# A change to a kernel

A Trainium2 kernel in raw Bass. Each change is traced through the code before it is run; then its result is given, and at the end why.

## The inputs

The reference program's inputs, by name, type and shape:

~~~text
x: float32 [4, 128, 512]
ctx_1024: float32 [4, 2048, 512]
L0_xattn_cos: float32 [2048, 32]
L0_xattn_sin: float32 [2048, 32]
L0_xattn_ln_lat_g: float32 [512]
L0_xattn_ln_lat_b: float32 [512]
L0_xattn_ln_ctx_g: float32 [512]
L0_xattn_ln_ctx_b: float32 [512]
L0_xattn_Wq: float32 [512, 1024]
L0_xattn_Wkv: float32 [512, 2048]
L0_xattn_Wo: float32 [1024, 512]
L0_xattn_bo: float32 [512]
L0_attn_qkv_w: float32 [512, 1536]
L0_attn_qkv_b: float32 [1536]
L0_attn_proj_w: float32 [512, 512]
L0_attn_proj_b: float32 [512]
L0_ffn_router_w: float32 [512, 8]
L0_ffn_sg: float32 [512, 512]
L0_ffn_su: float32 [512, 512]
L0_ffn_sd: float32 [512, 512]
L0_ffn_wg: float32 [8, 512, 512]
L0_ffn_wu: float32 [8, 512, 512]
L0_ffn_wd: float32 [8, 512, 512]
~~~

## The kernel

This version passes the check below. Parts that the changes do not touch are left out, as marked.

~~~python
from contextlib import ExitStack
import concourse.bass as bass
from concourse import mybir
from concourse.alu_op_type import AluOpType as ALU
F32 = mybir.dt.float32
F32R = mybir.dt.float32r
U32 = mybir.dt.uint32
I32 = mybir.dt.int32
ACT = mybir.ActivationFunctionType
AX_X = mybir.AxisListType.X
P = 128
BATCH = 4
QUERIES = 128
CTX = 2048
DIM = 512
KT = DIM // P
EPS = 1e-5
HEADS = 16
DHEAD = 64
HALF = DHEAD // 2
INNER = HEADS * DHEAD
CLIP = 11.0
SCALE = DHEAD ** -0.5
CHUNK = 512
ROW_TILES = CHUNK // P
CHUNKS = CTX // CHUNK
STEPS = 8
BSTEPS = STEPS * CHUNKS
PAIRS = HEADS // 2
# ... lines 30 to 32 left out
LHEADS = 16
# ... lines 34 to 36 left out
EXPERTS = 8
# ... lines 38 to 41 left out
TOKENS = BATCH * QUERIES
def wait(eng, sem, value):
    if isinstance(value, int) and value <= 0:
        return
    eng.wait_ge(sem, value)
def context_rows(nc, ctx, d, keep):
    def sb(name, shape, dt=F32):
        return ctx.enter_context(nc.sbuf_tensor(name, shape, dt))
    def sem(name):
        return ctx.enter_context(nc.semaphore(name))
# ... lines 52 to 61 left out
    r["x_lo"] = sb("x_lo", [P, 2, KT, CHUNK], F32R)
# ... lines 63 to 68 left out
    r["tr_ready"] = sem("tr_ready")
    r["full_ready"] = sem("full_ready")
    r["hi_ready"] = sem("hi_ready")
# ... lines 72 to 74 left out
    wait(sp, r["tr_ready"], tile - (ROW_TILES - 1))
# ... lines 76 to 97 left out
        tr = nc.tensor.transpose(r["ps_tr"][:, k, :], r["row_in"][:, slot, k * P:(k + 1) * P], r["ident"][:])
    tr.then_inc(r["tr_ready"], 1)
def scale_row_tile(nc, r, dve, tile, slot):
    wait(dve, r["tr_ready"], tile + 1)
# ... lines 102 to 111 left out
    wait(pool, r["hi_ready"], tile + 1)
    cols = slice(slot * P, (slot + 1) * P)
    nc.gpsimd.tensor_tensor(r["x_lo"][:, buf, :, cols], r["x_full"][:, slot % 2],
                            r["x_hi"][:, buf, :, cols].bitcast(F32), ALU.subtract).then_inc(r["lo_ready"], 1)
def load_angles(sp, d, keep, chunk, slot):
    for i, n in enumerate(("cos", "sin")):
        angles = bass.AP(d[n].tensor, chunk * CHUNK, [[CTX, HALF], [0, P // HALF], [1, CHUNK]])
        sp.dma_start(keep["angles"][:, slot, i, :], angles).then_inc(keep["angles_landed"][slot], 16)
def prepare(nc, d, keep, rows):
    with ExitStack() as ctx:
        def sb(name, shape, dt=F32):
            return ctx.enter_context(nc.sbuf_tensor(name, shape, dt))
        def sem(name):
            return ctx.enter_context(nc.semaphore(name))
# ... lines 126 to 137 left out
        ps = ctx.enter_context(nc.psum_tensor("a_ps", [P, 7, 512], F32))
        rows["ps_tr"] = ctx.enter_context(nc.psum_tensor("a_ps_tr", [P, KT, P], F32))
        x_landed = [sem(f"a_x_landed{i}") for i in range(BATCH)]
# ... lines 141 to 151 left out
        tr_ready = sem("a_tr_ready")
# ... lines 153 to 204 left out
                nc.gpsimd.tensor_tensor(piece("lo", n), w_raw[:, n % 2], piece("hi", n).bitcast(F32),
                                        ALU.subtract).then_inc(raw_lo, 1)
# ... lines 207 to 242 left out
            def link(ins):
                chain[0] += 1
                ins.then_inc(dve_step, 1)
                dve.wait_ge(dve_step, chain[0])
# ... lines 247 to 294 left out
        def _(pe):
# ... lines 296 to 299 left out
                    tr = nc.tensor.transpose(ps[:, b, t * P:(t + 1) * P], x_in[:, b, t * P:(t + 1) * P], keep["ident"][:])
# ... lines 301 to 303 left out
            for m in range(PAIRS):
                if m >= 7:
                    pe.wait_ge(q_lo, m - 6)
                for t in range(KT):
                    mm = nc.tensor.matmul(ps[:, q_bank(m), :], wq[:, t, m * P:(m + 1) * P], lat_t[:, t, :],
                                          start=(t == 0), stop=(t == KT - 1))
                mm.then_inc(q_ready, 1)
                if m < ROW_TILES:
                    transpose_row_tile(nc, rows, pe, m, m)
def attend(nc, d, keep, rows):
    with ExitStack() as ctx:
        def sb(name, shape, dt=F32):
            return ctx.enter_context(nc.sbuf_tensor(name, shape, dt))
        def psum(name, shape):
            return ctx.enter_context(nc.psum_tensor(name, shape, F32))
        def sem(name):
            return ctx.enter_context(nc.semaphore(name))
        wk_hi, wk_lo, wv_hi, wv_lo = (keep[n] for n in ("wk_hi", "wk_lo", "wv_hi", "wv_lo"))
        angles, v_hi = keep["angles"], keep["v_hi"]
        x_hi, x_lo = rows["x_hi"], rows["x_lo"]
        turned = [keep["turned"], sb("turned_odd", [P, 4, CHUNK])[:]]
        def parts_of(slot):
            a_cos, b_cos, b_sin, a_sin = (turned[slot][:, i, :] for i in range(4))
            return a_cos, b_cos, b_sin, a_sin
        def highs_of(slot):
            _, _, b_sin, a_sin = parts_of(slot)
# ... lines 330 to 332 left out
        queries = sb("queries", [P, QUERY_SLOTS, 2, 2, QUERIES], F32R)
        probs = sb("probs", [P, 2, 2, CHUNK])
        p_parts = sb("p_parts", [P, 2, 2, CHUNK], F32R)
# ... lines 336 to 341 stand in the diff
        ps_o = psum("ps_o", [P, 512])
# ... lines 343 to 348 stand in the diff
        k_ready = sem("k_ready")
        k_turned = sem("k_turned")
# ... lines 351 to 353 left out
        keys_landed = [sem(f"keys_landed{i}") for i in range(2)]
# ... lines 355 to 367 left out
        attn_stored = [sem(f"attn_stored{i}") for i in range(2)]
        STORES = PAIRS // 2
        ROWS_OF_BATCH = CTX // P
        GROUPS = BSTEPS // 2
# ... lines 372 to 402 left out
        def _(sp):
            def load_queries(b, pair):
                slot = pair % QUERY_SLOTS
                for side in range(2):
                    whose = d["q_scratch"][pair % PAIRS].rearrange("(j e) b c -> b e j c", j=2)[b + pair // BSTEPS]
                    there = queries[DHEAD * side:DHEAD * (side + 1), slot].rearrange("e j w n -> e j (w n)")
# ... lines 409 to 415 stand in the diff
                    whose = b + pair // BSTEPS
                    wait(sp, attn_ready, PAIRS * whose + (m + 1))
                    sp.dma_start(d["attn_scratch"][whose][:, m * P:(m + 1) * P], attn[:, m % 2, :]).then_inc(attn_stored[m % 2], 16)
                if t % 2 == 0:
# ... lines 420 to 422 left out
                    if tile is not None:
                        wait(sp, rows["tr_ready"], b * ROWS_OF_BATCH + (tile - 3))
                        slot = tile % ROW_TILES
                        sp.dma_start(rows["row_in"][:, slot, :],
                                     rows["source"][b * ROWS_OF_BATCH + tile]).then_inc(rows["row_landed"][slot], 16)
# ... lines 428 to 430 left out
                if t % STEPS == 2 and exists(b, t - 2 + STEPS):
                    wait(sp, k_turned, b * BSTEPS + t - 2)
                    load_angles(sp, d, keep, (t // STEPS + 1) % CHUNKS, (t // STEPS + 1) % 2)
                if t % 2 == 0 and exists(b, t - 2):
                    group = b * GROUPS + (t // 2 - 1)
                    slot = (t // 2 - 1) % 2
                    a_cos, b_cos, _, _ = parts_of(slot)
                    first_hi, second_hi = highs_of(slot)
                    parts = ((rope_hi, first_hi, 1), (rope_hi, second_hi, 2),
                             (rope_lo, a_cos, 1), (rope_lo, b_cos, 2))
                    for i, (made, part, n) in enumerate(parts):
# ... lines 442 to 456 stand in the diff
        @block.gpsimd
        def _(pool):
# ... lines 459 to 469 left out
            def step(b, t):
                low_probs(b, t - VALUE_LAG)
                clip(b, t - SCORE_LAG)
                if t % 2 == 0 and exists(b, t - 2):
                    group = b * GROUPS + (t // 2 - 1)
                    slot = (t // 2 - 1) % 2
                    a_cos, b_cos, _, _ = parts_of(slot)
# ... lines 477 to 482 left out
                if tile is not None:
                    row_tile_power(nc, rows, pool, b * ROWS_OF_BATCH + tile, tile % ROW_TILES)
                tile = row_tile_of(b, t - 2)
                if tile is not None:
                    row_tile_low(nc, rows, pool, b * ROWS_OF_BATCH + tile, tile // ROW_TILES % 2, tile % ROW_TILES)
# ... lines 488 to 493 stand in the diff
                    wait(act, probs_ready, b * BSTEPS + (pair + 1))
                    wait(act, o_ready, b * BSTEPS + pair)
                    for j in range(2):
                        nc.scalar.activation(p_parts[:, 0, j, :], probs[:, pair % 2, j, :], ACT.Copy).then_inc(p_hi_ready, 1)
                pair = t - SCORE_LAG
                if exists(b, pair):
                    wait(act, s_ready, b * BSTEPS + (pair + 1))
                    wait(act, p_lo_ready, b * (2 * BSTEPS) + (2 * pair - 2))
                    nc.scalar.activation(probs[:, pair % 2].rearrange("p j (i n) -> p (j i) n", n=P),
                                         ps_s[:, :, :, 1, :].rearrange("p j i n -> p (j i) n"),
                                         ACT.Copy).then_inc(s_copied, 1)
                if exists(b, t - 1):
                    p = (t - 1) % STEPS
                    wait(act, v_ready, b * BSTEPS + t)
                    half = p // ROW_TILES
                    used = t - 1 - p - STEPS + 4 * (half + 1)
                    wait(act, o_ready, b * BSTEPS + (max(used, 1) if t >= STEPS else used))
                    nc.scalar.activation(v_hi[:, p % ROW_TILES, 8 * half:8 * half + 8, 0:DHEAD],
                                         ps_v[:, (t - 1) % 2, :].rearrange("p (h e) -> p h e", e=DHEAD), ACT.Copy).then_inc(v_hi_ready, 1)
                group = b * GROUPS + (t // 2 - 1)
                def rope_high(n):
                    if t % 2 == 0 and exists(b, t - 2):
                        slot = (t // 2 - 1) % 2
# ... lines 517 to 522 stand in the diff
                    wait(act, rows["tr_ready"], whole + 1)
                    wait(act, rows["lo_ready"], whole - 1)
                    for k in range(KT):
                        out = nc.scalar.activation(rows["x_full"][:, tile % 2, k, :], rows["ps_tr"][:, k, :], ACT.Identity,
# ... lines 527 to 529 left out
                if exists(b, pair):
# ... lines 531 to 536 stand in the diff
                    row_tile_high(nc, rows, act, b * ROWS_OF_BATCH + tile, tile // ROW_TILES % 2, tile % ROW_TILES)
            run(act, step)
        @block.vector
        def _(dve):
            def rotate(b, t):
                if not exists(b, t):
                    return
                turn = t // STEPS % 2
                a_cos, b_cos, b_sin, a_sin = parts_of(t // 2 % 2)
                if t % STEPS == 0:
                    wait(dve, keep["angles_landed"][turn], 32 * (b * (CHUNKS // 2) + (t // STEPS // 2 + 1)))
                wait(dve, k_ready, b * BSTEPS + t + 1)
                if t % 2 == 0:
                    wait(dve, keys_landed[t // 2 % 2], 64 * (b * (GROUPS // 2) + t // 4))
                    nc.vector.tensor_tensor(a_cos, ps_k[:], angles[:, turn, 0, :], ALU.mult)
                    nc.vector.tensor_tensor(a_sin, ps_k[:], angles[:, turn, 1, :], ALU.mult).then_inc(k_turned, 1)
                else:
                    nc.vector.tensor_tensor(b_sin, ps_k[:], angles[:, turn, 1, :], ALU.mult)
                    nc.vector.tensor_tensor(b_cos, ps_k[:], angles[:, turn, 0, :], ALU.mult).then_inc(k_turned, 1)
            def combine(b, t, n):
                if t % 2 == 0 and exists(b, t - 2):
                    a_cos, b_cos, b_sin, a_sin = parts_of((t // 2 - 1) % 2)
                    wait(dve, k_turned, b * BSTEPS + t)
                    if n == 0:
                        nc.vector.tensor_tensor(a_cos, a_cos, b_sin, ALU.subtract).then_inc(rope_ready, 1)
                    else:
                        nc.vector.tensor_tensor(b_cos, b_cos, a_sin, ALU.add).then_inc(rope_ready, 1)
# ... lines 564 to 627 left out
        def _(pe):
# ... lines 629 to 642 left out
            def values(b, t, ks):
                if exists(b, t):
# ... lines 645 to 650 left out
                    for k in ks:
# ... lines 652 to 656 left out
                        mm = nc.tensor.matmul(out, x_lo[:, buf, k, cols], wv_hi[:, k, heads], start=False, stop=(k == KT - 1))
                    if ks[-1] == KT - 1:
                        mm.then_inc(v_ready, 1)
            def keys_of(b, t):
                if exists(b, t):
                    p = t % STEPS
                    buf = t // STEPS % 2
                    if p == 0:
                        wait(pe, rows["lo_ready"], b * ROWS_OF_BATCH + (t // STEPS + 1) * ROW_TILES)
                    wait(pe, k_turned, b * BSTEPS + t)
                    for k in range(KT):
                        cols = slice(p * P, (p + 1) * P)
                        nc.tensor.matmul(ps_k[:], wk_hi[:, k, cols], x_hi[:, buf, k, :], start=(k == 0), stop=False)
                        nc.tensor.matmul(ps_k[:], wk_hi[:, k, cols], x_lo[:, buf, k, :], start=False, stop=False)
                        mm = nc.tensor.matmul(ps_k[:], wk_lo[:, k, cols], x_hi[:, buf, k, :], start=False, stop=(k == KT - 1))
                    mm.then_inc(k_ready, 1)
            def turn_sums(b, pair):
                if ends_batch(b, pair):
                    wait(pe, o_added, b * BSTEPS + (pair + 1))
                    if exists(b, pair + 2):
                        wait(pe, s_taken, b * BSTEPS + (pair + 3))
                    for j in range(2):
                        tr = nc.tensor.transpose(turned_sums[:, j, :], acc[:, 2 * (pair % STEPS) + j, :],
                                                 keep["ident"][0:DHEAD + 1, 0:DHEAD + 1])
                    tr.then_inc(o_turned, 1)
            def weigh(b, pair):
                if exists(b, pair):
# ... lines 684 to 686 left out
                    if tile is not None:
                        wait(pe, rows["full_ready"], b * ROWS_OF_BATCH + tile + 1)
                    wait(pe, v_stored, b * BSTEPS + (pair - m + 4 * (m // 4 + 1)))
                    for j in range(2):
                        wait(pe, p_lo_ready, b * (2 * BSTEPS) + (2 * pair + j + 1))
                        for i in range(ROW_TILES):
                            cols = slice(i * P, (i + 1) * P)
                            nc.tensor.matmul(sums[:, j, :], v_hi[:, i, 2 * m + j, :], p_parts[:, 0, j, cols],
                                             start=(i == 0), stop=False)
                            nc.tensor.matmul(sums[0:DHEAD, j, :], v_lo[:, i, 2 * m + j, :], p_parts[:, 0, j, cols],
                                             start=False, stop=False)
# ... lines 698 to 705 stand in the diff
                    if exists(b, t - VALUE_LAG - 1):
                        wait(pe, o_added, b * BSTEPS + (t - VALUE_LAG))
                    transpose_row_tile(nc, rows, pe, b * ROWS_OF_BATCH + tile, tile % ROW_TILES)
                values(b, t, (2, 3))
# ... lines 710 to 715 stand in the diff
        def sb(name, shape, dt=F32):
            return ctx.enter_context(nc.sbuf_tensor(name, shape, dt))
        def sem(name):
            return ctx.enter_context(nc.semaphore(name))
        x3, xt_hi, xt_lo = (keep[n] for n in ("x3", "xt_hi", "xt_lo"))
# ... lines 721 to 729 stand in the diff
        proj_w = sb("proj_w", [P, KT, DIM])
        router_w = sb("router_w", [P, KT, EXPERTS])
        x_norm = keep["x_norm"]
# ... lines 733 to 740 left out
        half = sb("half", [P, BATCH, 2 * LHEADS])
        block_mask = sb("block_mask", [P, P])
        peak = sb("peak", [P, BATCH])
        squares = attn
        bo, proj_b = (sb(n, [P, DIM])[:] for n in ("bo", "proj_b"))
        out_t = keep["attn_early"].rearrange("p b (t n) -> p (b t) n", n=TOKENS)
        kv = attn_t[:, 0:KT, :]
# ... lines 748 to 764 stand in the diff
        norm_ready = sem("c_norm_ready")
        x_turned = sem("c_x_turned")
# ... lines 767 to 780 left out
        hi_ready = sem("c_hi_ready")
# ... lines 782 to 789 left out
        until_keys = {i: n + 1 for n, (i, j) in enumerate(products) if j == 1}
# ... lines 791 to 798 stand in the diff
            sp.dma_start(router_w[:], tiles("router_w")).then_inc(small_landed, 16)
            for j in range(3):
                sp.dma_start(keep["split_raw"][j], tiles("qkv_w")[:, :, j * DIM:(j + 1) * DIM]).then_inc(qkv_landed[j], 16)
            sp.dma_start(proj_w[:], tiles("proj_w")).then_inc(proj_landed, 16)
            for w in (GATE, UP, DOWN):
                sp.wait_ge(qkv_lo_ready, w + 1)
                sp.dma_start(keep["split_raw"][w], d[WEIGHTS[w]][0]).then_inc(keep["split_landed"][w], 16)
            sp.wait_ge(wo_done, BATCH)
            sp.dma_start(keep["split_raw"][3], d["gate"][1]).then_inc(keep["split_landed"][3], 16)
            sp.dma_start(keep["down_room"], d["down"][1]).then_inc(keep["down_landed"][0], 16)
# ... lines 809 to 812 left out
        def _(pool):
# ... lines 814 to 831 left out
            nc.gpsimd.affine_select(out=keep["below"][:], in_=keep["below"][:], compare_op=ALU.is_gt, fill=0.0,
                                    base=0, pattern=[[1, P]], channel_multiplier=-1).then_inc(const_ready, 1)
            def powers(n, b):
# ... lines 835 to 843 stand in the diff
                powers(BATCH + b, b)
        @block.scalar
        def _(act):
            def turned(out, bank, done):
                nc.scalar.activation(out, ps[:, bank, :].rearrange("p (t n) -> p t n", n=P), ACT.Copy).then_inc(done, 1)
# ... lines 849 to 872 stand in the diff
                act.wait_ge(x_turned, BATCH + b + 1)
                cols = slice(b * P, (b + 1) * P)
                turned(x_t[:, :, cols], b, x_t_ready)
                turned(xt_hi[:, :, cols], b, hi_ready)
        @block.vector
        def _(dve):
            chain = [0]
            def link(ins):
                chain[0] += 1
                ins.then_inc(dve_step, 1)
                dve.wait_ge(dve_step, chain[0])
            def variance(source, b):
                link(nc.vector.bn_stats(stats[:, b, :], source[:, b, :]))
                link(nc.vector.bn_aggr(mean_var[:, b, :], stats[:, b, :]))
                nc.vector.tensor_scalar(var_eps[:, b:b + 1], mean_var[:, b, 1:2], EPS, None, ALU.add).then_inc(var_ready, 1)
            def normalise(source, n, b):
                dve.wait_ge(rstd_ready, n + 1)
                nc.vector.tensor_scalar(x_norm[:, b, :], source[:, b, :], mean_var[:, b, 0:1],
                                        rstd[:, b:b + 1], ALU.subtract, ALU.mult).then_inc(norm_ready, 1)
            def split_low(w):
# ... lines 893 to 916 stand in the diff
                    nc.vector.tensor_tensor(qkv_lo[i], keep["split_raw"][i], qkv_hi[i].bitcast(F32),
                                            ALU.subtract).then_inc(qkv_lo_ready, 1)
                normalise(x_res, i, b)
# ... lines 920 to 926 stand in the diff
                heads = qkv[:, b, 0:2 * DIM].rearrange("p (h e) -> p h e", e=LD)
# ... lines 928 to 934 stand in the diff
                if j == 1:
                    dve.wait_ge(squares_ready, i + 1)
                    nc.vector.tensor_reduce(sums[:, b, :], squares[b].rearrange("p (h e) -> p h e", e=LD), AX_X,
                                            ALU.add).then_inc(sums_ready, 1)
                    if i >= 1:
                        unit(i - 1)
# ... lines 941 to 947 stand in the diff
            for b in range(BATCH):
                add = nc.vector.tensor_tensor(x_res[:, b, :], x_res[:, b, :], proj_b, ALU.add)
            link(add)
# ... lines 951 to 957 left out
            for b in range(BATCH):
                cols = slice(b * P, (b + 1) * P)
                dve.wait_ge(hi_ready, BATCH + b + 1)
# ... lines 961 to 968 left out
        def _(pe):
            def turn(out_bank, source, done):
# ... lines 971 to 997 stand in the diff
                for t in range(KT):
                    cols = slice(b * P, (b + 1) * P)
                    out = ps[:, n % 8, :]
                    nc.tensor.matmul(out, xt_hi[:, t, cols], qkv_hi[j][:, t, :], start=(t == 0), stop=False)
                    nc.tensor.matmul(out, xt_hi[:, t, cols], qkv_lo[j][:, t, :], start=False, stop=False)
# ... lines 1003 to 1009 stand in the diff
                    k = qkv[:, b, DIM + g * P:DIM + (g + 1) * P]
# ... lines 1011 to 1017 stand in the diff
                    mm = nc.tensor.matmul(ps[:, b, g * P:(g + 1) * P], kv[:, g, b * P:(b + 1) * P],
                                          q_t[:, g, b * P:(b + 1) * P], start=True, stop=True)
                mm.then_inc(out_done, 1)
            pe.wait_ge(proj_landed, 16)
            for b in range(BATCH):
                pe.wait_ge(out_t_ready, b + 2 if b < BATCH - 1 else BATCH)
                for t in range(KT):
                    mm = nc.tensor.matmul(ps[:, 4 + b, :], out_t[:, t, b * P:(b + 1) * P], proj_w[:, t, :],
                                          start=(t == 0), stop=(t == KT - 1))
                mm.then_inc(proj_done, 1)
# ... lines 1028 to 1030 left out
            for b in range(BATCH):
                pe.wait_ge(x_t_ready, b + 1)
                for t in range(KT):
                    mm = nc.tensor.matmul(ps[:, 4, b * EXPERTS:(b + 1) * EXPERTS], x_t[:, t, b * P:(b + 1) * P],
                                          router_w[:, t, :], start=(t == 0), stop=(t == KT - 1))
            mm.then_inc(logits_done, 1)
def experts(nc, d, keep):
    with ExitStack() as ctx:
        def sb(name, shape, dt=F32):
            return ctx.enter_context(nc.sbuf_tensor(name, shape, dt))
        def sem(name):
# ... lines 1042 to 1054 stand in the diff
        rt_lo = sb("rt_lo", [P, 2, KT, P], F32R)
        ht = sb("ht", [P, 2, KT, P])
# ... lines 1057 to 1062 left out
        before = sb("before", [P, BATCH + 1, EXPERTS])
# ... lines 1064 to 1073 left out
        ps_gate = ctx.enter_context(nc.psum_tensor("ps_gate", [P, 2, 512], F32))
        ps_up = ctx.enter_context(nc.psum_tensor("ps_up", [P, 2, 512], F32))
        ps_y = ctx.enter_context(nc.psum_tensor("ps_y", [P, BATCH, 512], F32))
        ps_rows = ps_gate[:, 1, :].rearrange("p (t n) -> p t n", n=P)
# ... lines 1078 to 1084 stand in the diff
        silu_ready = sem("silu_ready")
        hidden_ready = sem("hidden_ready")
# ... lines 1087 to 1226 left out
            def link(ins):
                chain[0] += 1
                ins.then_inc(router_step, 1)
                dve.wait_ge(router_step, chain[0])
# ... lines 1231 to 1341 left out
            def turn(to, source, t):
                return nc.tensor.transpose(to[:, t, :], source[:, t * P:(t + 1) * P], keep["ident"][:])
# ... lines 1344 to 1422 left out
def program(nc, d):
    d["q_scratch"] = nc.dram_tensor("q_scratch", (PAIRS, P, BATCH, 2 * QUERIES), F32).ap()
    d["row_scratch"] = nc.dram_tensor("row_scratch", (BLOCKS * P, DIM), F32).ap()
    d["y_scratch"] = nc.dram_tensor("y_scratch", (BLOCKS * P, DIM), F32).ap()
    d["attn_scratch"] = nc.dram_tensor("attn_scratch", (BATCH, P, INNER), F32).ap()
    with ExitStack() as ctx:
        def sb(name, shape, dt=F32):
            return ctx.enter_context(nc.sbuf_tensor(name, shape, dt))
        def sem(name):
            return ctx.enter_context(nc.semaphore(name))
        keep = {"ident": sb("ident", [P, P]), "minus_half": sb("minus_half", [P, 8])}
        keep["x_hi"] = sb("x_hi", [P, 2, KT, CHUNK], F32R)
        room = sb("row_room", [P, BATCH - 1, INNER])
        keep["row_in"] = room[:, 0:2, :].rearrange("p a (t n) -> p (a t) n", n=DIM)
        keep["x_full"] = room[:, 2, :].rearrange("p (a t n) -> p a t n", a=2, n=P)
        keep["attn_early"], keep["attn_last"] = room[:, 0:2, :], room[:, 2, :]
# ... lines 1439 to 1454 stand in the diff
            keep["q_stored"] = [inner.enter_context(nc.semaphore(f"q_stored{i}")) for i in range(2)]
            rows = context_rows(nc, inner, d, keep)
            prepare(nc, d, keep, rows)
            attend(nc, d, keep, rows)
        keep["x3"] = sb("x3", [P, BATCH, DIM])
        keep["xt_hi"] = sb("xt_hi", [P, KT, TOKENS], F32R)
        keep["xt_lo"] = sb("xt_lo", [P, KT, TOKENS], F32R)
        keep["routed"] = sb("routed", [P, BATCH, EXPERTS])
# ... lines 1463 to 1466 left out
        keep["below"], keep["all_ones"] = (sb(n, [P, P]) for n in ("below", "all_ones"))
        keep["zeros"] = sb("zeros", [P, DIM])
# ... lines 1469 to 1474 stand in the diff
        keep["down_landed"] = [sem(f"down_landed{i}") for i in range(3)]
        keep["rows_zeroed"] = sem("rows_zeroed")
        mix(nc, d, keep)
        experts(nc, d, keep)
def kernel(**inputs):
    import numpy as np
    import concourse.bacc as bacc
# ... lines 1482 to 1488 left out
    wk = wkv[:, :INNER].reshape(DIM, HEADS // 4, 4, 2, HALF).transpose(0, 1, 3, 4, 2).reshape(DIM, INNER)
# ... lines 1490 to 1510 left out
        "down": tiled(np.concatenate([a["L0_ffn_sd"][None], a["L0_ffn_wd"]])),
# ... lines 1512 to 1522 left out
~~~

## The check

Each version is built for the chip and then run in the instruction-level simulator with its race detector on. The run must end, and the outputs must be finite and agree with the reference within bounds. A version can fail by a data race, a semaphore race, a deadlock, NaN or inf, wrong values, a read of memory that it has not written, or a refusal by the build. The simulator fills memory that was never written with NaN and refuses most reads of bytes that still belong to an earlier tile.

## Change 1, to the kernel above

~~~diff
--- before.py
+++ after.py
@@ -336,6 +336,8 @@
         acc = sb("acc", [DHEAD + 1, HEADS, QUERIES])
         recip = sb("recip", [P, 2])
         attn = sb("attn", [P, 2, 2 * DHEAD])
+        attn_whole = [keep["attn_early"][:, 0, :], keep["attn_early"][:, 1, :], sb("attn_third", [P, INNER])[:]]
+        attn_t, wo = keep["attn_t"], keep["wo"]
         ps_s = psum("ps_s", [P, 2, ROW_TILES, 2, QUERIES])
         ps_v = psum("ps_v", [P, 2, 512])
         ps_k = psum("ps_k", [P, 512])
@@ -343,6 +345,7 @@
         sums = ps_o[0:DHEAD + 1, 0:2 * QUERIES].rearrange("p (j n) -> p j n", n=QUERIES)
         rows["ps_tr"] = ps_o[:].rearrange("p (t n) -> p t n", n=P)
         turned_sums = ps_s[:, 0, 0:2, 0, 0:DHEAD + 1]
+        wo_banks = [ps_k[:], ps_v[:, 0, :], ps_v[:, 1, :]]
         v_ready = sem("v_ready")
         v_hi_ready = sem("v_hi_ready")
         v_stored = sem("v_stored")
@@ -409,7 +412,19 @@
                     sp.dma_start(there.bitcast(F32), whose).then_inc(q_landed[slot], 16)
             for i in range(2):
                 sp.wait_ge(keep["q_stored"][i], 16 * PAIRS // 2)
+            def early_loads(t):
+                if t == BSTEPS - STEPS:
+                    wait(sp, rows["tr_ready"], BATCH * ROWS_OF_BATCH)
+                    for i in range(2):
+                        wait(sp, attn_stored[i], 16 * STORES * (BATCH - 1))
+                    for i, whose in enumerate(attn_whole):
+                        sp.dma_start(whose, d["attn_scratch"][i]).then_inc(keep["attn_landed"], 16)
+                if t == BSTEPS:
+                    wait(sp, k_ready, BATCH * BSTEPS)
+                    sp.dma_start(keep["wo"], d["wo"].rearrange("(t p) n -> p t n", p=P)).then_inc(keep["wo_landed"], 16)
             def step(b, t):
+                if isinstance(b, int) and b == BATCH - 1:
+                    early_loads(t)
                 pair = t - VALUE_LAG - 2
                 if ends_batch(b, pair) and not last_batch(b, pair):
                     m = pair % STEPS
@@ -442,15 +457,6 @@
                         wait(sp, made, 2 * group + n)
                         sp.dma_start(keys[HALF * i:HALF * (i + 1), slot].bitcast(F32),
                                      part.bitcast(F32)).then_inc(keys_landed[slot], 16)
-                if isinstance(b, int) and b == BATCH - 1 and t == BSTEPS + 1:
-                    for i in range(2):
-                        wait(sp, keys_landed[i], 64 * BATCH * BSTEPS // 4)
-                    sp.dma_start(keep["wo"][:], d["wo"].rearrange("(t p) n -> p t n", p=P)).then_inc(keep["wo_landed"], 16)
-                    wait(sp, rows["tr_ready"], BATCH * ROWS_OF_BATCH)
-                    for i in range(2):
-                        wait(sp, attn_stored[i], 16 * STORES * (BATCH - 1))
-                    for early in range(2):
-                        sp.dma_start(keep["attn_early"][:, early, :], d["attn_scratch"][early]).then_inc(keep["attn_landed"], 16)
             run(sp, step)
             for i in range(2):
                 sp.wait_ge(attn_stored[i], 16 * STORES * (BATCH - 1))
@@ -488,6 +494,15 @@
             run(pool, step)
         @block.scalar
         def _(act):
+            def early_turned(n):
+                whose, half = n // 2, 1 - n % 2
+                wait(act, keep["attn_turned"], n + 1)
+                if n == 0:
+                    wait(act, keys_landed[0], 64 * BATCH * GROUPS // 2)
+                if n == 1:
+                    wait(act, k_turned, BATCH * BSTEPS)
+                nc.scalar.activation(attn_t[:, half * KT:(half + 1) * KT, whose * P:(whose + 1) * P],
+                                     ps_v[:, n % 2, :].rearrange("p (t n) -> p t n", n=P), ACT.Copy).then_inc(keep["attn_t_ready"], 1)
             def step(b, t):
                 pair = t - VALUE_LAG
                 if exists(b, pair):
@@ -517,6 +532,10 @@
                         wait(act, rope_ready, 2 * group + (n + 1))
                         nc.scalar.activation(highs_of(slot)[n], parts_of(slot)[n], ACT.Copy).then_inc(rope_hi, 1)
                 rope_high(0)
+                if isinstance(b, int) and b == BATCH - 1 and BSTEPS <= t < BSTEPS + BATCH - 1:
+                    early_turned(2 * (t - BSTEPS))
+                    if t > BSTEPS:
+                        early_turned(2 * (t - BSTEPS) + 1)
                 tile = row_tile_of(b, t)
                 if tile is not None:
                     whole = b * ROWS_OF_BATCH + tile
@@ -531,6 +550,8 @@
                     wait(act, clipped, b * BSTEPS + (pair + 1))
                     nc.scalar.activation(probs[:, pair % 2], probs[:, pair % 2], ACT.Exp, scale=SCALE).then_inc(probs_ready, 1)
                 rope_high(1)
+                if isinstance(b, int) and b == BATCH - 1 and t == BSTEPS:
+                    early_turned(1)
                 tile = row_tile_of(b, t - 1)
                 if tile is not None:
                     wait(act, k_ready, b * BSTEPS + STEPS * (tile // ROW_TILES - 1))
@@ -698,8 +719,44 @@
                             mm = nc.tensor.matmul(sums[:, j, :], v_hi[:, i, 2 * m + j, :], p_parts[:, 1, j, cols],
                                                   start=False, stop=(i == ROW_TILES - 1))
                     mm.then_inc(o_ready, 1)
+            def turn_early(n):
+                whose, half = n // 2, 1 - n % 2
+                if n == 0:
+                    wait(pe, keep["attn_landed"], 16 * (BATCH - 1))
+                wait(pe, v_stored, BATCH * BSTEPS - 1 + n % 2)
+                if n >= 2:
+                    wait(pe, keep["attn_t_ready"], n - 1)
+                for k in range(KT):
+                    cols = slice((half * KT + k) * P, (half * KT + k + 1) * P)
+                    tr = nc.tensor.transpose(ps_v[:, n % 2, k * P:(k + 1) * P], attn_whole[whose][:, cols], keep["ident"][:])
+                tr.then_inc(keep["attn_turned"], 1)
+            def project_early(whose, half):
+                if half == 0:
+                    wait(pe, keep["wo_landed"], 16)
+                    wait(pe, k_turned, BATCH * BSTEPS)
+                    wait(pe, keep["attn_t_ready"], 2 * (BATCH - 1) if whose else 2)
+                for k in range(half * KT, (half + 1) * KT):
+                    mm = nc.tensor.matmul(wo_banks[whose], attn_t[:, k, whose * P:(whose + 1) * P], wo[:, k, :],
+                                          start=(k == 0), stop=(k == 2 * KT - 1))
+                if half == 1:
+                    mm.then_inc(keep["wo_done"], 1)
+            def fill(t, part):
+                if t == BSTEPS:
+                    for n in ((0, 1), (2, 3))[part]:
+                        turn_early(n)
+                elif t == BSTEPS + 1 and part == 0:
+                    for n in (4, 5):
+                        turn_early(n)
+                elif t == BSTEPS + 1:
+                    project_early(0, 0)
+                    project_early(0, 1)
+                elif t < BSTEPS + BATCH:
+                    project_early(t - BSTEPS - 1, part)
             def step(b, t):
+                ending = isinstance(b, int) and b == BATCH - 1 and t >= BSTEPS
                 score(b, t - SCORE_LAG)
+                if ending:
+                    fill(t, 0)
                 values(b, t, (0, 1))
                 tile = row_tile_of(b, t)
                 if tile is not None:
@@ -710,6 +767,8 @@
                 turn_sums(b, t - VALUE_LAG - 1)
                 keys_of(b, t)
                 weigh(b, t - VALUE_LAG)
+                if ending:
+                    fill(t, 1)
             run(pe, step)
 def mix(nc, d, keep):
     with ExitStack() as ctx:
@@ -721,9 +780,9 @@
         ident, wo, routed = keep["ident"], keep["wo"], keep["routed"]
         late = sb("attn_late", [P, INNER])
         attn = [keep["attn_last"], keep["attn_early"][:, 0, :], keep["attn_early"][:, 1, :], late[:]]
-        batch_of = [BATCH - 1] + list(range(BATCH - 1))
-        attn_t = sb("attn_t", [P, INNER // P, TOKENS])
-        x_res = sb("x_res", [P, BATCH, DIM])
+        attn_t, x_res = keep["attn_t"], x3
+        wo_bank = [6, 4, 5, 3]
+        row_bank = [6, 4, 5, 7]
         qkv_hi = [keep["gate_hi"]] + [sb(f"qkv_hi{j}", [P, KT, DIM], F32R)[:] for j in (1, 2)]
         qkv_lo = [keep["gate_lo"]] + [sb(f"qkv_lo{j}", [P, KT, DIM], F32R)[:] for j in (1, 2)]
         qkv_b = sb("qkv_b", [P, 3 * DIM])
@@ -748,17 +807,14 @@
         x_t = kv
         q_t = attn_t[:, KT:2 * KT, :]
         ps = ctx.enter_context(nc.psum_tensor("c_ps", [P, 8, 512], F32))
-        late_landed = sem("c_late_landed")
-        x_landed = sem("c_x_landed")
         small_landed = sem("c_small_landed")
         qkv_landed = [sem(f"c_qkv_landed{j}") for j in range(3)]
         qkv_hi_ready = sem("c_qkv_hi_ready")
         qkv_lo_ready = sem("c_qkv_lo_ready")
         proj_landed = sem("c_proj_landed")
         const_ready = sem("c_const_ready")
-        attn_turned = sem("c_attn_turned")
-        attn_t_ready = [sem(f"c_attn_t_ready{i}") for i in range(2)]
-        wo_done = sem("c_wo_done")
+        attn_turned, attn_t_ready, wo_done = (keep[n] for n in ("attn_turned", "attn_t_ready", "wo_done"))
+        x_landed = sem("c_x_landed")
         dve_step = sem("c_dve_step")
         var_ready = sem("c_var_ready")
         rstd_ready = sem("c_rstd_ready")
@@ -791,8 +847,7 @@
         block = ctx.enter_context(nc.Block())
         @block.sync
         def _(sp):
-            sp.dma_start(late[:], d["attn_scratch"][2]).then_inc(late_landed, 16)
-            sp.dma_start(x_res[:], d["x"].rearrange("b n d -> n b d")).then_inc(x_landed, 16)
+            sp.dma_start(x3[:], d["x"].rearrange("b n d -> n b d")).then_inc(x_landed, 16)
             sp.dma_start(bo, rows_of("bo", DIM)).then_inc(small_landed, 16)
             sp.dma_start(qkv_b[:], rows_of("qkv_b", 3 * DIM)).then_inc(small_landed, 16)
             sp.dma_start(proj_b, rows_of("proj_b", DIM)).then_inc(small_landed, 16)
@@ -835,9 +890,9 @@
                 pool.wait_ge(var_ready, n + 1)
                 nc.gpsimd.tensor_tensor(rstd[:, b:b + 1], var_eps[:, b:b + 1], keep["minus_half"][:, 0:1],
                                         ALU.pow).then_inc(rstd_ready, 1)
-            for i, b in enumerate(batch_of):
+            for i, b in enumerate(range(BATCH)):
                 powers(i, b)
-            for i, b in enumerate(batch_of):
+            for i, b in enumerate(range(BATCH)):
                 pool.wait_ge(sums_ready, i + 1)
                 nc.gpsimd.tensor_tensor(norms[:, b, :], sums[:, b, :], half[:, b, :], ALU.pow).then_inc(roots_ready, 1)
             for b in range(BATCH):
@@ -849,24 +904,23 @@
             def split_high(w):
                 act.wait_ge(keep["split_landed"][w], 16)
                 nc.scalar.activation(keep["gate_hi"], keep["split_raw"][w], ACT.Copy).then_inc(keep["split_hi"], 1)
-            for i, b in enumerate(batch_of):
-                act.wait_ge(attn_turned, 2 * i + 2)
-                turned(attn_t[:, KT:2 * KT, b * P:(b + 1) * P], 2 * i + 1, attn_t_ready[1])
+            act.wait_ge(attn_turned, 2 * BATCH)
+            turned(attn_t[:, KT:2 * KT, (BATCH - 1) * P:BATCH * P], 1, attn_t_ready)
             for j in range(3):
                 act.wait_ge(qkv_landed[j], 16)
                 nc.scalar.activation(qkv_hi[j], keep["split_raw"][j], ACT.Copy).then_inc(qkv_hi_ready, 1)
-            for i, b in enumerate(batch_of):
+            for i, b in enumerate(range(BATCH)):
                 act.wait_ge(x_turned, i + 1)
-                turned(xt_hi[:, :, b * P:(b + 1) * P], 4 + b, hi_ready)
-            for i, b in enumerate(batch_of):
+                turned(xt_hi[:, :, b * P:(b + 1) * P], row_bank[b], hi_ready)
+            for i, b in enumerate(range(BATCH)):
                 act.wait_ge(qkv_ready, until_keys[i])
                 nc.scalar.activation(squares[b], qkv[:, b, 0:2 * DIM], ACT.Square).then_inc(squares_ready, 1)
             act.wait_ge(qkv_done, until_keys[BATCH - 1])
             split_high(GATE)
-            for i, b in enumerate(batch_of):
+            for i, b in enumerate(range(BATCH)):
                 act.wait_ge(q_turned, i + 1)
                 turned(q_t[:, :, b * P:(b + 1) * P], 4 + b, q_t_ready)
-            for i, b in enumerate(batch_of):
+            for i, b in enumerate(range(BATCH)):
                 act.wait_ge(out_done, i + 1)
                 turned(out_t[:, :, b * P:(b + 1) * P], b, out_t_ready)
             for b in range(BATCH):
@@ -893,24 +947,23 @@
                 dve.wait_ge(keep["split_hi"], 1)
                 nc.vector.tensor_tensor(keep["gate_lo"], keep["split_raw"][w], keep["gate_hi"].bitcast(F32),
                                         ALU.subtract).then_inc(keep["split_lo"], 1)
-            for i, b in enumerate(batch_of):
-                dve.wait_ge(attn_turned, 2 * i + 1)
-                nc.vector.tensor_copy(attn_t[:, 0:KT, b * P:(b + 1) * P],
-                                      ps[:, 2 * i, :].rearrange("p (t n) -> p t n", n=P)).then_inc(attn_t_ready[0], 1)
+            dve.wait_ge(attn_turned, 2 * BATCH - 1)
+            nc.vector.tensor_copy(attn_t[:, 0:KT, (BATCH - 1) * P:BATCH * P],
+                                  ps[:, 0, :].rearrange("p (t n) -> p t n", n=P)).then_inc(attn_t_ready, 1)
             dve.wait_ge(x_landed, 16)
             dve.wait_ge(small_landed, 16 * 4)
             for b in range(BATCH):
                 add = nc.vector.tensor_tensor(x_res[:, b, :], x_res[:, b, :], bo, ALU.add)
             link(add)
             def rows_low(i):
-                b = batch_of[i]
+                b = i
                 cols = slice(b * P, (b + 1) * P)
                 dve.wait_ge(hi_ready, i + 1)
-                nc.vector.tensor_tensor(xt_lo[:, :, cols], ps[:, 4 + b, :].rearrange("p (t n) -> p t n", n=P),
+                nc.vector.tensor_tensor(xt_lo[:, :, cols], ps[:, row_bank[b], :].rearrange("p (t n) -> p t n", n=P),
                                         xt_hi[:, :, cols].bitcast(F32), ALU.subtract).then_inc(lo_ready, 1)
-            for i, b in enumerate(batch_of):
+            for i, b in enumerate(range(BATCH)):
                 dve.wait_ge(wo_done, i + 1)
-                link(nc.vector.tensor_tensor(x_res[:, b, :], ps[:, b, :], x_res[:, b, :], ALU.add))
+                link(nc.vector.tensor_tensor(x_res[:, b, :], ps[:, wo_bank[b], :], x_res[:, b, :], ALU.add))
                 variance(x_res, b)
                 if i < 3:
                     dve.wait_ge(qkv_hi_ready, i + 1)
@@ -920,7 +973,7 @@
             for i in range(BATCH):
                 rows_low(i)
             def unit(i):
-                b = batch_of[i]
+                b = i
                 dve.wait_ge(roots_ready, i + 1)
                 link(nc.vector.tensor_scalar(norms[:, b, :], norms[:, b, :], NORM_EPS, None, ALU.max))
                 link(nc.vector.reciprocal(norms[:, b, :], norms[:, b, :]))
@@ -928,7 +981,7 @@
                 scale = norms[:, b, :].unsqueeze(2).to_broadcast([P, 2 * LHEADS, LD])
                 nc.vector.tensor_tensor(heads, heads, scale, ALU.mult).then_inc(unit_ready, 1)
             for n, (i, j) in enumerate(products):
-                b = batch_of[i]
+                b = i
                 dve.wait_ge(qkv_done, n + 1)
                 nc.vector.tensor_tensor(qkv[:, b, j * DIM:(j + 1) * DIM], ps[:, n % 8, :],
                                         qkv_b[:, j * DIM:(j + 1) * DIM], ALU.add).then_inc(qkv_ready, 1)
@@ -941,7 +994,7 @@
             unit(BATCH - 1)
             split_low(GATE)
             dve.wait_ge(const_ready, 3 + GROUP)
-            for i, b in enumerate(batch_of):
+            for i, b in enumerate(range(BATCH)):
                 dve.wait_ge(kv_done, i + 1)
                 nc.vector.tensor_tensor(kv[:, :, b * P:(b + 1) * P], ps[:, b, :].rearrange("p (t n) -> p t n", n=P),
                                         block_mask[:].unsqueeze(1).to_broadcast([P, KT, P]), ALU.mult).then_inc(kv_ready, 1)
@@ -971,27 +1024,20 @@
                 for t in range(KT):
                     tr = nc.tensor.transpose(ps[:, out_bank, t * P:(t + 1) * P], source[:, t * P:(t + 1) * P], ident[:])
                 tr.then_inc(done, 1)
-            for i in range(BATCH):
-                if i == 1:
-                    pe.wait_ge(keep["attn_landed"], 16 * 2)
-                if i == 3:
-                    pe.wait_ge(late_landed, 16)
-                turn(2 * i, attn[i][:, 0:DIM], attn_turned)
-                turn(2 * i + 1, attn[i][:, DIM:2 * DIM], attn_turned)
-            pe.wait_ge(keep["wo_landed"], 16)
-            for i, b in enumerate(batch_of):
-                pe.wait_ge(attn_t_ready[0], max(i, b // 2) + 1)
-                pe.wait_ge(attn_t_ready[1], max(i, b // 2) + 1)
-                for t in range(INNER // P):
-                    mm = nc.tensor.matmul(ps[:, b, :], attn_t[:, t, b * P:(b + 1) * P], wo[:, t, :],
-                                          start=(t == 0), stop=(t == INNER // P - 1))
-                mm.then_inc(wo_done, 1)
-            for i, b in enumerate(batch_of):
+            for half in range(2):
+                turn(half, attn[0][:, half * DIM:(half + 1) * DIM], attn_turned)
+            b = BATCH - 1
+            pe.wait_ge(attn_t_ready, 2 * BATCH)
+            for t in range(INNER // P):
+                mm = nc.tensor.matmul(ps[:, wo_bank[b], :], attn_t[:, t, b * P:(b + 1) * P], wo[:, t, :],
+                                      start=(t == 0), stop=(t == INNER // P - 1))
+            mm.then_inc(wo_done, 1)
+            for i, b in enumerate(range(BATCH)):
                 pe.wait_ge(norm_ready, i + 1)
-                turn(4 + b, x_norm[:, b, :], x_turned)
+                turn(row_bank[b], x_norm[:, b, :], x_turned)
             pe.wait_ge(qkv_lo_ready, 3)
             for n, (i, j) in enumerate(products):
-                b = batch_of[i]
+                b = i
                 pe.wait_ge(lo_ready, 1 if i == 0 else BATCH)
                 if n >= 8:
                     pe.wait_ge(qkv_ready, n - 7)
@@ -1003,7 +1049,7 @@
                     mm = nc.tensor.matmul(out, xt_lo[:, t, cols], qkv_hi[j][:, t, :], start=False, stop=(t == KT - 1))
                 mm.then_inc(qkv_done, 1)
             pe.wait_ge(qkv_ready, 3 * BATCH)
-            for i, b in enumerate(batch_of):
+            for i, b in enumerate(range(BATCH)):
                 pe.wait_ge(unit_ready, i + 1)
                 turn(4 + b, qkv[:, b, 0:DIM], q_turned)
                 for g in range(KT):
@@ -1011,7 +1057,7 @@
                     v = qkv[:, b, 2 * DIM + g * P:2 * DIM + (g + 1) * P]
                     mm = nc.tensor.matmul(ps[:, b, g * P:(g + 1) * P], k, v, start=True, stop=True)
                 mm.then_inc(kv_done, 1)
-            for i, b in enumerate(batch_of):
+            for i, b in enumerate(range(BATCH)):
                 pe.wait_ge(kv_ready, i + 1)
                 pe.wait_ge(q_t_ready, i + 1)
                 for g in range(KT):
@@ -1042,13 +1088,12 @@
             return ctx.enter_context(nc.semaphore(name))
         x3, xt_hi, xt_lo, routed, x_norm = (keep[n] for n in ("x3", "xt_hi", "xt_lo", "routed", "x_norm"))
         numbers, slots, starts, extra_at, below, ones = (keep[n] for n in ("numbers", "slots", "starts", "extra_at", "below", "all_ones"))
-        raw, down = keep["split_raw"], [keep["down_room"]] + [sb(f"down{i}", [P, KT, DIM])[:] for i in range(2)]
+        raw, down = keep["split_raw"], [keep["down_room"]] + [keep["x_room"][:, KT * i:KT * (i + 1), :] for i in range(2)]
         w_hi = [keep["gate_hi"]] + [sb(f"w_hi{i}", [P, KT, DIM], F32R)[:] for i in range(1, 4)]
         w_lo = [keep["gate_lo"]] + [sb(f"w_lo{i}", [P, KT, DIM], F32R)[:] for i in range(1, 4)]
         silu = sb("silu", [P, 2, TOKENS])
         hidden = sb("hidden", [P, 2, TOKENS])
-        h_hi = sb("h_hi", [P, KT, TOKENS], F32R)
-        h_lo = sb("h_lo", [P, KT, TOKENS], F32R)
+        h_hi, h_lo = (keep["wk_hi"][:, 2 * i:2 * i + 2, :].rearrange("p k (a n) -> p (k a) n", n=TOKENS) for i in range(2))
         y = sb("y", [P, BATCH, DIM])
         rows = keep["attn_early"].rearrange("p a (t n) -> p (a t) n", n=DIM)
         rt_hi = sb("rt_hi", [P, 2, KT, P], F32R)
@@ -1078,7 +1123,7 @@
         ps_turn = ps_up[:, 1, :].rearrange("p (t n) -> p t n", n=P)
         ranks = ps_y[:, 0, 0:BATCH * EXPERTS].rearrange("p (b e) -> p b e", e=EXPERTS)
         counts = ps_y[:, 0, BATCH * EXPERTS:(BATCH + 1) * EXPERTS]
-        gathered = [h_hi[:].bitcast(F32), h_lo[:].bitcast(F32)]
+        gathered = [h_hi.bitcast(F32), h_lo.bitcast(F32)]
         raw_landed, split_hi, split_lo = keep["split_landed"], keep["split_hi"], keep["split_lo"]
         down_landed = keep["down_landed"]
         gate_up_done = sem("gate_up_done")
@@ -1439,16 +1484,22 @@
         room = sb("wo_room", [P, 2 * KT, DIM])
         keep["angles"] = room[:, 0:KT, :].rearrange("p (a c) n -> p a c n", a=2)
         keep["turned"] = room[:, KT:2 * KT, :]
-        keep["wo"] = room
+        keep["attn_t"] = room
         keep["angles_landed"] = [sem(f"angles_landed{i}") for i in range(2)]
         keep["wo_landed"] = sem("wo_landed")
         keep["attn_landed"] = sem("attn_landed")
+        wk = {"hi": sb("wk_hi", [P, KT, INNER], F32R)}
+        with nc.sbuf_tensor("wk_lo", [P, KT, INNER], F32R) as wk["lo"]:
+            pass
+        keep["wo"] = sb("wo", [P, 2 * KT, DIM])[:]
+        for n in ("attn_turned", "attn_t_ready", "wo_done"):
+            keep[n] = sem(n)
         with ExitStack() as inner:
             def sbi(name, shape, dt=F32):
                 return inner.enter_context(nc.sbuf_tensor(name, shape, dt))
-            for w in ("wk", "wv"):
-                for part in ("hi", "lo"):
-                    keep[f"{w}_{part}"] = sbi(f"{w}_{part}", [P, KT, INNER], F32R)
+            for part in ("hi", "lo"):
+                keep[f"wk_{part}"] = wk[part]
+                keep[f"wv_{part}"] = sbi(f"wv_{part}", [P, KT, INNER], F32R)
             keep["ctx_g"] = sbi("ctx_g", [P, KT])
             keep["ctx_b"] = sbi("ctx_b", [P, KT])
             keep["v_hi"] = sbi("v_hi", [P, ROW_TILES, HEADS, DHEAD + 1], F32R)
@@ -1469,6 +1520,7 @@
         keep["x_norm"] = sb("x_norm", [P, BATCH, DIM])
         keep["split_raw"] = [sb(f"{n}_raw", [P, KT, DIM])[:] for n in WEIGHTS] + [keep["wo"][:, 0:KT, :]]
         keep["down_room"] = keep["wo"][:, KT:2 * KT, :]
+        keep["x_room"] = room
         keep["gate_hi"], keep["gate_lo"] = keep["x_hi"][:, 0], keep["x_hi"][:, 1]
         keep["split_landed"] = [sem(f"split_landed{i}") for i in range(4)]
         keep["split_hi"], keep["split_lo"] = sem("split_hi"), sem("split_lo")
~~~

### Trace

1. Inventory, in diff order.
- attend buffers: `attn_whole` (attn_early 0 and 1, plus new `attn_third`, 4 KiB per partition), `attn_t`, `wo`, `wo_banks`.
- SP: `early_loads` at t=24 and t=32 of batch 3; the old block at t=33 is gone.
- ACT: `early_turned(n)`, n=0..5, at t=32, 33, 34.
- PE: `turn_early`, `project_early`, `fill` on ps_v and ps_k.
- mix: `batch_of` removed; `x_res` becomes x3; `attn_t` becomes kept memory; `wo_bank`, `row_bank`; three semaphores become kept ones.
- experts: down[1:] in `x_room`, h_hi/h_lo in wk_hi.
- program: room becomes attn_t; wk_lo is closed at once and `wo` is allocated after it.

2. PSUM geometry. ps_s is 2·4·2·128·4 = 8192 B, banks 0 to 3; ps_v is 4 and 5; ps_k is 6; ps_o is 7. `wo_banks = [ps_k, ps_v0, ps_v1]` gives 6, 4, 5, matching `wo_bank = [6, 4, 5, 3]` when c_ps takes all eight banks. prepare puts `a_ps` (7 banks) before `a_ps_tr`, the same counting.

3. SP at b=3, t=24. Does `attn_early` overwrite live row_in? `wait(sp, rows["tr_ready"], 64)` covers all 64 row transposes, which read row_in. attn_stored: 3 batches × 8 pairs over 2 semaphores is 12 stores each, 192 = 16·4·3. The stores of batch 2 come at pair = t−VALUE_LAG−2 in −8..−1, so they are queued early in batch 3. Three loads add 48, and PE waits 16·3. Could tr_ready 64 stall SP for ever? keys_of(24) needs lo_ready 64, and PE reaches it before any later key work, so the last transpose precedes t=24 on PE. The schedule of `row_tile_of` is left out; the printed dependencies show no cycle, provided the row loads run ahead of their transposes.

4. wo over wk_lo. Both are 16 KiB. wk_lo's last reader is the third matmul in keys_of(31) of batch 3, and that same `mm` carries k_ready. SP waits `k_ready, 128` before loading wo. The Trainium skill states that matmuls complete in program order, so that count covers all readers.

5. attn_t over angles and turned. n=0: half=1, room[4:8], columns 0:128, which is turned slot 0. Its last group is t//2−1=14, issued at SP t=30. Each slot sees 8 groups per batch, 4 DMAs each: 64·8·4=2048, and ACT waits 64·4·16//2=2048. Those DMAs wait on rope_hi and rope_lo, so the ACT and Pool accesses are behind it as well. At t=32 the group is 15, slot 1, in `turned_odd`. n=1: half=0, room[0:4], the angles. `k_turned, 128` covers every rotate; the final angle load at t=18 was awaited by DVE before it used the angles. n=2..5 follow on the same ACT queue.

6. ps_v reuse. turn_early(0) writes bank 4 and waits v_stored 127, which is v(30). turn_early(1) writes bank 5 and waits 128, v(31). n=2 waits attn_t_ready 1, n=3 waits 2, n=4 waits 3, n=5 waits 4: each is the ACT read of the same bank. project_early(1) waits 6, so both banks are read before the matmuls overwrite them. project_early(0) goes to ps_k after k_turned 128.

7. Cross-engine order at t=32. PE: score, turn 0, turn 1, turn_sums, weigh, turn 2, turn 3. ACT: p_hi, probs copy, v_hi(31), rope_high(0), turned 0, Exp, rope_high(1), turned 1. The probs copy needs score of step 32, issued before fill. p_hi needs o_ready from step 31. v_hi(31) comes before turned 0 on ACT, so v_stored 128 can be produced. turned 0 needs only attn_turned 1. turn 3 needs turned 1, which needs turn 1, clip and the rotates. No loop among these.

8. Could DVE close a loop? turn 1 asks for v(31) one step earlier than bank reuse otherwise would. If DVE in step 32 waited for o_turned of that same PE step before storing v(31), PE would never reach turn_sums. DVE's step order is in lines 564 to 627, left out. turn_sums itself waits o_added for pair t−VALUE_LAG−1, so the addition uses weigh of step 31 and is satisfiable. The remaining question stays open as a risk.

9. t=33, 34, 35. At t=33 PE runs turns 4 and 5 after score; ACT's turned 2 and 3 need attn_turned 3 and 4, already issued, and o_ready from weigh of step 32, issued before turns 2 and 3. At t=34 ACT does 4 and 5, giving 6; PE's project_early(1,0) then passes. At t=35 project_early(2) runs on bank 5 in two halves, k=0..3 then 4..7. weigh and score fall between the halves in other banks, so the zero region of `start=(k == 0)` does not touch them. wo_done ends at 3. Pair 31 still has to be weighed at t=31+VALUE_LAG; v for m=0 needs pair+4 stored, so that lag is at least 4 and t=35 is reached.

10. mix, first part. PE transposes attn[0] into banks 0 and 1, raising attn_turned to 7 and 8. DVE waits 7 and copies bank 0; ACT waits 8 and copies bank 1. Both raise attn_t_ready, but PE waits 8, the total, so no partial value is ambiguous. The product for b=3 goes to bank 3, wo_done 4. DVE reads banks 6, 4, 5, 3 in order. Row turns reuse 6 after norm_ready 1, 4 after 2, 5 after 3; bank 7 is idle. A different row bank is written while DVE reads, so there is no collision.

11. mix, products. With i=0 they wait lo_ready 1, i.e. after DVE has passed all four wo reads; for n<3 they use banks 0 to 2. From i=1 `lo_ready` 4 guards 4 to 7. The exact list is left out. Removing the rotation means sums, roots, unit, kv and q all use i=b consistently. `out_t_ready` b+2 is now stronger than the b+1 needed. SP waits wo_done 4 before overwriting wo with gate and down.

12. x_res as x3: the load follows attend's block, `x_landed` 16 is awaited, and the additions are elementwise in place. kv overwrites attn_t only after all wo matmuls, through the norm and product chain.

13. experts. `wk_hi[:, 2i:2i+2, :]` is [128, 2, 1024], rearranged to [128, 4, 512] F32R, the old shape; `h_hi.bitcast` on an AP is fine. down[1:] takes room after x_t's router reads in mix; its loads are in left-out lines of the later block. Space: attend grows 4 KiB for attn_third; mix gains 32 KiB of kept tensors and loses 16+8; experts balance at zero. Full totals cannot be formed.

14. Weighing. Counts, banks and aliases agree throughout. The riskiest new access is ACT writing attn_t over turned and angles, closed by `wait(act, keys_landed[0], ...)` and `wait(act, k_turned, ...)`. What remains is the unseen DVE order behind v_stored 128, which would show as a deadlock, and the space total. The forecast is a pass.

Verdict before the run: it passes the check (chance of passing: 77 in 100).

### Result

The version read memory that it had not written, or went out of bounds.

~~~text
RuntimeError: Attempt to read data for psum tensor c_ps (id: 7) accessed memory that's potentially conflicting with
  - ps_k (line 318, 
~~~

## Trying a fix

The message, cut after `(line 318,`, refuses a read through `c_ps` of bytes belonging to `ps_k`; line 318 is the `psum` helper in `attend`. `project_early(0, ...)` writes batch 0's sum through `ps_k`, bank 6. `mix` opens `c_ps` over the same banks, and DVE's first sum reads `ps[:, wo_bank[b], :]` with `wo_bank[0]` 6. No write through `c_ps` touches bank 6 before that; its row transpose waits for `norm_ready`. Step 2 matched bank numbers, but the read also needs the tensor that wrote the bytes. The new `wo_bank` read set this off; batches 1 and 2 repeat it with `ps_v`, banks 4 and 5. A repair must read all three through `wo_banks`. Passing those views on leaves the allocations and matmuls alone; batch 3's bank 3 is written through `c_ps`.

~~~diff
--- before.py
+++ after.py
@@ -346,5 +346,5 @@
         rows["ps_tr"] = ps_o[:].rearrange("p (t n) -> p t n", n=P)
         turned_sums = ps_s[:, 0, 0:2, 0, 0:DHEAD + 1]
-        wo_banks = [ps_k[:], ps_v[:, 0, :], ps_v[:, 1, :]]
+        wo_banks = keep["wo_banks"] = [ps_k[:], ps_v[:, 0, :], ps_v[:, 1, :]]
         v_ready = sem("v_ready")
         v_hi_ready = sem("v_hi_ready")
@@ -808,4 +808,5 @@
         q_t = attn_t[:, KT:2 * KT, :]
         ps = ctx.enter_context(nc.psum_tensor("c_ps", [P, 8, 512], F32))
+        wo_sums = keep["wo_banks"] + [ps[:, wo_bank[BATCH - 1], :]]
         small_landed = sem("c_small_landed")
         qkv_landed = [sem(f"c_qkv_landed{j}") for j in range(3)]
@@ -964,5 +965,5 @@
             for i, b in enumerate(range(BATCH)):
                 dve.wait_ge(wo_done, i + 1)
-                link(nc.vector.tensor_tensor(x_res[:, b, :], ps[:, wo_bank[b], :], x_res[:, b, :], ALU.add))
+                link(nc.vector.tensor_tensor(x_res[:, b, :], wo_sums[b], x_res[:, b, :], ALU.add))
                 variance(x_res, b)
                 if i < 3:
~~~

Each of the four sums is now read through the tensor that wrote it, at the same address and behind the same `wo_done` count. The row transposes later rewrite banks 6, 4 and 5 whole through `c_ps` before ACT reads them. No space or count changes. The new risk is using `ps_k` and `ps_v` after `attend` closes them; `wk_lo` is already used that way. A later fault in `mix` or `experts` may have been hidden, yet a pass is likelier. Chance of passing: 77 in 100.

The patched version passed the check.

The pass bears out the ownership reading and shows no further fault behind it. The patched version was not run on a chip. It reads the same addresses in the same order, so only the check is quieted; nothing of the change is given up. "A repair must read all three through `wo_banks`" is too strong: one tensor spanning both scopes would also keep the owner. The patch still rests on `c_ps` leaving banks 6, 4 and 5 alone until DVE has read them. In the printed lines PE first writes them through `c_ps` in the row turns, each behind its batch's `norm_ready`.

## Why change 1 failed

The Check section gives the deciding rule: most reads of bytes that still belong to an earlier tile are refused, here even though the address is the intended one. Before the change all four products were written through `c_ps` inside `mix`, which protected the same addition. `wo_done` already orders the read after the matmul, and the Trainium skill's PSUM page says that data persists even across kernels. A chip would likely read the right sums, so only the checker objects.

The trace in hindsight. Steps 2 and 10 give the right bank numbers but stop short of the rule. Step 2 ended at equal bank numbers. Step 10 had "DVE reads banks 6, 4, 5, 3 in order" without asking under which name each had been written. The printed code showed it: the `psum` helper enters its tensors in `attend`'s ExitStack, and `mix` opens a new one but runs matmuls only for b=3 before reading all four.

Step 14's "Counts, banks and aliases agree throughout" is false of the aliases for that reason, and its two remaining risks, the DVE order and the space total, are not where the run failed.

Two sentences beside the fault are also wrong. Step 7's "turned 0 needs only attn_turned 1" leaves out `wait(act, keys_landed[0], ...)`, which step 5 counts. Step 9's "weigh and score fall between the halves" is false of score: `score(b, t - SCORE_LAG)` comes before `fill(t, 0)`. Between the halves at t=35 come `turn_sums` and `weigh`, which write ps_s and ps_o, so the conclusion about the zero region stands.

To carry over. When a change carries on-chip results from one allocation scope into the next, check that each read goes through the tensor that last wrote those bytes, or a view of it; a matching address or bank number does not satisfy this simulator's ownership check.
